# A change to a kernel

A Trainium2 kernel in raw Bass. Each change is traced through the code before it is run; then its result is given, and at the end why.

## The reference

~~~python
import numpy as np
import jax
import jax.numpy as jnp
def _softmax(x, axis=-1):
    return jax.nn.softmax(x, axis=axis)
def _gelu(x):
    return jax.nn.gelu(x, approximate=True)
def _silu(x):
    return jax.nn.silu(x)
def _sigmoid(x):
    return jax.nn.sigmoid(x)
def _layernorm(x, axis=-1, eps=1e-05):
    m = jnp.mean(x, axis=axis, keepdims=True)
    v = jnp.var(x, axis=axis, keepdims=True)
    return (x - m) / jnp.sqrt(v + eps)
def _scatter_add(tgt, idx, src, axis=0):
    return tgt.at[idx].add(src)
def _segment_sum(src, seg, n):
    return jax.ops.segment_sum(src, seg, n)
kernel_name = 'mk_seq_preln_d1_jaxref_r4_45ac32'
def setup_inputs(seed: int=0):
    np.random.seed(seed)
    _w = jnp.asarray
    def _L0_attn_setup():
        import jax, jax.numpy as jnp
        import numpy as np
        B, T, D, N = (2, 512, 256, 16)
        DT_RANK = 64
        def _selective_scan(A_bar, B_bar, C):
            def step(h, inputs):
                a_t, b_t, c_t = inputs
                h = a_t * h + b_t
                y_t = jnp.einsum('bdn,bn->bd', h, c_t)
                return (h, y_t)
            h0 = jnp.zeros(A_bar.shape[:1] + A_bar.shape[2:], dtype=A_bar.dtype)
            xs = (jnp.moveaxis(A_bar, 1, 0), jnp.moveaxis(B_bar, 1, 0), jnp.moveaxis(C, 1, 0))
            _, ys = jax.lax.scan(step, h0, xs)
            return jnp.moveaxis(ys, 0, 1)
        key = jax.random.key(seed)
        ks = jax.random.split(key, 8)
        x = jax.random.normal(ks[0], (B, T, D), dtype=jnp.float32)
        W_B = jax.random.normal(ks[1], (N, D), dtype=jnp.float32) / np.sqrt(D)
        W_C = jax.random.normal(ks[2], (N, D), dtype=jnp.float32) / np.sqrt(D)
        W_dt1 = jax.random.normal(ks[3], (DT_RANK, D), dtype=jnp.float32) / np.sqrt(D)
        W_dt2 = jax.random.normal(ks[4], (D, DT_RANK), dtype=jnp.float32) / np.sqrt(DT_RANK)
        dt_min, dt_max = (0.001, 0.1)
        u = jax.random.uniform(ks[5], (D,), dtype=jnp.float32)
        dt_init = jnp.clip(jnp.exp(u * (np.log(dt_max) - np.log(dt_min)) + np.log(dt_min)), 0.0001, None)
        b_dt2 = dt_init + jnp.log(-jnp.expm1(-dt_init))
        a = jax.random.uniform(ks[6], (N,), dtype=jnp.float32) * 0.5 + 0.5
        log_A = jnp.broadcast_to(jnp.log(a)[None, :], (D, N)).copy()
        D_skip = jnp.ones((D,), dtype=jnp.float32)
        return {'x': x, 'W_B': W_B, 'W_C': W_C, 'W_dt1': W_dt1, 'W_dt2': W_dt2, 'b_dt2': b_dt2, 'log_A': log_A, 'D_skip': D_skip}
    _L0_attn_in = _L0_attn_setup()
    def _L0_ffn_setup():
        import jax, jax.numpy as jnp
        import numpy as np
        B, S, D, E, H = (4, 512, 256, 8, 1024)
        key = jax.random.key(seed)
        ks = jax.random.split(key, 7)
        scale_d = 1.0 / np.sqrt(D)
        scale_h = 1.0 / np.sqrt(H)
        return {'x': jax.random.normal(ks[0], (B, S, D), dtype=jnp.float32), 'Wr': jax.random.uniform(ks[1], (D, E), jnp.float32, -scale_d, scale_d), 'br': jnp.zeros((E,), jnp.float32), 'W1': jax.random.uniform(ks[2], (E, D, H), jnp.float32, -scale_d, scale_d), 'b1': jax.random.uniform(ks[3], (E, H), jnp.float32, -scale_d, scale_d), 'W2': jax.random.uniform(ks[4], (E, H, D), jnp.float32, -scale_h, scale_h), 'b2': jax.random.uniform(ks[5], (E, D), jnp.float32, -scale_h, scale_h)}
    _L0_ffn_in = _L0_ffn_setup()
    _d = {'L0_attn_x': _L0_attn_in['x'], 'L0_attn_W_B': _L0_attn_in['W_B'], 'L0_attn_W_C': _L0_attn_in['W_C'], 'L0_attn_W_dt1': _L0_attn_in['W_dt1'], 'L0_attn_W_dt2': _L0_attn_in['W_dt2'], 'L0_attn_b_dt2': _L0_attn_in['b_dt2'], 'L0_attn_log_A': _L0_attn_in['log_A'], 'L0_attn_D_skip': _L0_attn_in['D_skip'], 'L0_ffn_Wr': _L0_ffn_in['Wr'], 'L0_ffn_br': _L0_ffn_in['br'], 'L0_ffn_W1': _L0_ffn_in['W1'], 'L0_ffn_b1': _L0_ffn_in['b1'], 'L0_ffn_W2': _L0_ffn_in['W2'], 'L0_ffn_b2': _L0_ffn_in['b2']}
    _x0 = _d['L0_attn_x']
    _d['L0_attn_x'] = jax.random.normal(jax.random.fold_in(jax.random.key(seed), 1), (2, 2048, 256), dtype=_x0.dtype)
    del _x0
    return _d
def reference(L0_attn_x, L0_attn_W_B, L0_attn_W_C, L0_attn_W_dt1, L0_attn_W_dt2, L0_attn_b_dt2, L0_attn_log_A, L0_attn_D_skip, L0_ffn_Wr, L0_ffn_br, L0_ffn_W1, L0_ffn_b1, L0_ffn_W2, L0_ffn_b2):
    def _L0_attn_ref(x, W_B, W_C, W_dt1, W_dt2, b_dt2, log_A, D_skip):
        import jax, jax.numpy as jnp
        import numpy as np
        B, T, D, N = (2, 512, 256, 16)
        DT_RANK = 64
        def _selective_scan(A_bar, B_bar, C):
            def step(h, inputs):
                a_t, b_t, c_t = inputs
                h = a_t * h + b_t
                y_t = jnp.einsum('bdn,bn->bd', h, c_t)
                return (h, y_t)
            h0 = jnp.zeros(A_bar.shape[:1] + A_bar.shape[2:], dtype=A_bar.dtype)
            xs = (jnp.moveaxis(A_bar, 1, 0), jnp.moveaxis(B_bar, 1, 0), jnp.moveaxis(C, 1, 0))
            _, ys = jax.lax.scan(step, h0, xs)
            return jnp.moveaxis(ys, 0, 1)
        B_t = jnp.einsum('btd,nd->btn', x, W_B)
        C_t = jnp.einsum('btd,nd->btn', x, W_C)
        dt_raw = jnp.einsum('btr,dr->btd', jnp.einsum('btd,rd->btr', x, W_dt1), W_dt2) + b_dt2
        dt = jax.nn.softplus(dt_raw)
        A = -jnp.exp(log_A)
        A_bar = jnp.exp(dt[..., None] * A[None, None])
        dB = (A_bar - 1.0) / (A[None, None] + 1e-08)
        B_bar = dB * x[..., None] * B_t[:, :, None, :]
        y = _selective_scan(A_bar, B_bar, C_t)
        return y + D_skip * x
    def _L0_ffn_ref(x, Wr, br, W1, b1, W2, b2):
        import jax, jax.numpy as jnp
        import numpy as np
        B, S, D, E, H = (4, 512, 256, 8, 1024)
        route_logits = jnp.einsum('bsd,de->bse', x, Wr) + br
        routing_weights = jax.nn.softmax(route_logits, axis=-1)
        selected_expert = jnp.argmax(routing_weights, axis=-1)
        num_experts = W1.shape[0]
        out = jnp.zeros_like(x)
        for e in range(num_experts):
            h = jax.nn.gelu(jnp.einsum('bsd,dh->bsh', x, W1[e]) + b1[e], approximate=False)
            y = jnp.einsum('bsh,hd->bsd', h, W2[e]) + b2[e]
            out = jnp.where((selected_expert == e)[..., None], y, out)
        return out
    x = L0_attn_x
    x = x + _L0_attn_ref(_layernorm(x, axis=-1), L0_attn_W_B, L0_attn_W_C, L0_attn_W_dt1, L0_attn_W_dt2, L0_attn_b_dt2, L0_attn_log_A, L0_attn_D_skip)
    x = x + _L0_ffn_ref(_layernorm(x, axis=-1), L0_ffn_Wr, L0_ffn_br, L0_ffn_W1, L0_ffn_b1, L0_ffn_W2, L0_ffn_b2)
    return x
_drawn_inputs = setup_inputs
def setup_inputs(seed=0):
    import zlib
    import numpy as np
    out = dict(_drawn_inputs(seed))
    spreads = {'L0_attn_D_skip': (1.0, 0.2), 'L0_ffn_br': (0.0, 0.1)}
    factors = {'L0_ffn_b1': 8.0, 'L0_ffn_b2': 6.951}
    for name, (base, spread) in spreads.items():
        noise = np.random.default_rng([zlib.crc32(name.encode()), seed]).standard_normal(out[name].shape)
        drawn = base * np.exp(spread * noise) if base else spread * noise
        out[name] = jnp.asarray(drawn.astype(out[name].dtype))
    for name, factor in factors.items():
        out[name] = (out[name] * factor).astype(out[name].dtype)
    return out
~~~

## The kernel

This version passes the check below. Parts that the changes do not touch are left out, as marked.

~~~python
from contextlib import ExitStack
from itertools import accumulate
import numpy as np
import concourse.bass as bass
from concourse import mybir
F32 = mybir.dt.float32
BF16 = mybir.dt.bfloat16
U32 = mybir.dt.uint32
ALU = mybir.AluOpType
ACT = mybir.ActivationFunctionType
AX = mybir.AxisListType
P = 128
B, T, D = 2, 2048, 256
N = 16
R = 64
E, H = 8, 1024
ROWS = B * T
TC = 512
NC = T // TC
NQ = B * NC
TI = TC // P
# ... lines 22 to 28 stand in the diff
NT = NQ * TI
KEPT = [m // N % NC < NC - 1 for m in range(N * NQ)]
# ... lines 31 to 33 left out
HALF = P // 2
BAND = 2 * (HALF + 1)
NR, NA, NH, NHC, NCS, NW, NB = 3, 4, 8, 8, 3, 4, 6
CBD = 2 * N + R
CS = 32
FULL = ROWS // P
SPLIT = (27, 29, 31, 33)
MT = FULL + len(SPLIT)
ENTRIES = FULL + 2 * len(SPLIT)
ROUND = float(2 ** 23)
SURE = -(-(BATCHES[0][1] * TC - E * (P - 1)) // P)
HEAD = 12
LOOPED = 24
LEVELS = BATCHES[0][1] * TI
CAP = ROWS // P
FAR_A, FAR_B = E * CAP, 2 * E * CAP + 1
FAR = float(ROWS)
# ... lines 51 to 55 left out
for _name, _w in SMALL.items():
    OFF[_name] = (_at, _at + _w)
    _at += _w
SW = _at
# ... lines 60 to 68 stand in the diff
    if q + 1 < NQ:
        at = {1: [("cbt", q)], 3: [("xn0", q + 1), ("xn1", q + 1)], 4: [("bcd_a", q + 1)], 5: [("bcd", q + 1)],
              6: [("brow", q + 1)], 7: [("dt2_0", q + 1)], 10: [("dt2_1", q + 1), ("vlast", q + 1)], 13: [("u_a", q)],
              14: [("u01", q), ("u23", q)]}
        if q:
# ... lines 74 to 81 stand in the diff
TAIL = (("rank", BATCHES[1][1] - 1),) + LATE[:4] + (("spread", 1),) + LATE[4:]
HOP, BANK, BEFORE, READ = {}, {}, {}, {}
_read = {"free": 0, "freev": 0}
_on = [None, None, None]
for _hop in ([(name, 0) for name in FIRST] + [x for q in range(NQ) for _, some in sorted(hops(q).items()) for x in some if x[0] not in PARTS]
             + list(TAIL)):
    _name, _q = _hop
    HOP[_hop] = len(HOP)
    BANK[_hop] = 2 if _hop in LATE else int(_name in ODD) if len(BANK) >= len(FIRST) else FIRST_BANK[len(BANK)]
    BEFORE[_hop], _on[BANK[_hop]] = _on[BANK[_hop]], _hop
    if _name in ("dt2_0", "dt2_1"):
# ... lines 93 to 102 stand in the diff
        READ[_hop] = ("slot", [b for _, b in BATCHES].index(_q + 1) + 1)
    else:
        _by = "freev" if _name in ("u01", "u23") else "free"
        _read[_by] += 1
        READ[_hop] = (_by, _read[_by])
# ... lines 108 to 122 left out
def wait_alone(eng, sem, value, met):
    value = value if isinstance(value, int) else eng.to_reg(value)
    eng.wait_ge(met, 1)
    eng.wait_ge(sem, value)
# ... lines 127 to 136 left out
def entry(t, half=0):
# ... lines 138 to 143 left out
def build(nc, x, small, w1, w2, b2, out):
    with ExitStack() as ctx:
        def sb(name, shape, dt=F32):
            return ctx.enter_context(nc.sbuf_tensor(name, shape, dt))
        def ps(name, shape):
            return ctx.enter_context(nc.psum_tensor(name, shape, F32))
        def sem(name):
            return ctx.enter_context(nc.semaphore(name))
# ... lines 152 to 158 stand in the diff
            lo, hi = OFF[name]
            return sm[:, lo + a:(hi if b is None else lo + b)]
        ident = col("ident")
        w1_sb = sb("w1_sb", [P, KD, E * H])
        w2_sb = sb("w2_sb", [P, E * KH * D])
# ... lines 164 to 169 left out
        def x_ahead(q):
            half, at = divmod((q - 1) * TI * D, E * H)
# ... lines 172 to 202 left out
        dts = [sb(f"dt{b}", [P, KD * TC]) for b in range(B)]
        mag = sb("mag", [P, KD * TC])
        bcds = sb("bcd", [P, TC])
        bcd = bcds[0:CBD + 1, :]
        hlast = [sb(f"hlast{b}", [P, ITEMS]) for b in range(B)]
        z = [sb(f"z{h}", [P, TC]) for h in range(KD)]
        cbt = z[0][:, 0:P]
# ... lines 210 to 229 left out
        lg = sb("lg", [P, NT, E])
        onehot = sb("onehot", [P, 4 * TI, E], BF16)
# ... lines 232 to 238 stand in the diff
        yo = [CbX[:, i * D:(i + 1) * D] for i in range(4)]
        mrow = [bcds[:, :], mag[:, 0:2 * D], mag[:, 2 * D:4 * D], Csbs[:, H:H + 2 * D]]
        b1c = [sb(f"b1c{i}", [P, KH]) for i in range(4)]
        gcol = [sb(f"gcol{i}", [P, 1], U32) for i in range(4)]
        ocol = [sb(f"ocol{i}", [P, 1], U32) for i in range(4)]
# ... lines 244 to 247 left out
        red = col("tri", 32, 33)
# ... lines 249 to 256 left out
        gsp = [sb(f"gsp{i}", [P, 1], U32) for i in range(len(SPLIT))]
        hs = xnrTs[:, :]
        w2c = row[:, :, :].rearrange("p i d -> p (i d)")
        pairs = tail[:, 256:256 + E]
# ... lines 261 to 270 stand in the diff
        where = sb("where", [P, 3, most])
# ... lines 272 to 283 left out
        YY = ps("YY", [P, 1024])
        def spot(name, q):
            return (misc[0][:, :], misc[1][:, :], YY[:, 512:1024])[BANK[name, q]]
# ... lines 287 to 306 left out
        s_pconst = sem("gpsimd_constants_built")
# ... lines 308 to 313 left out
        s_full = sem("shared_bank_filled")
# ... lines 315 to 317 left out
        s_C = [sem(f"C_spread{i}") for i in range(NB)]
# ... lines 319 to 340 left out
        s_pe = sem("exponentials")
# ... lines 342 to 352 stand in the diff
        s_tab = sem("table_steps")
# ... lines 354 to 378 left out
        def _(eng):
# ... lines 380 to 388 left out
            def store_C(q):
                wait_read(eng, "bcd", q)
                eng.dma_start(c_rows[q % 2], bcd[0:N, :]).then_inc(s_crow, 16)
            def spread_C(m):
# ... lines 393 to 395 left out
                if m >= NB:
                    wait(eng, s_hc, vector_before(last_use(m - NB) + 1))
                    wait(eng, s_Cs, pool_before(last_use(m - NB) + 1))
                eng.dma_start(Cb[m % NB], c_rows[q % 2, n:n + 1, :].to_broadcast([P, TC]))\
                   .then_inc(s_C[m % NB], 16)
            def chunk(q):
                for n in range(N):
# ... lines 403 to 406 left out
                    if n == 4 and 0 < q and q + 1 < NQ:
                        eng.wait_ge(s_wv, ITEMS * q)
                        wait_read(eng, "u23", q - 1)
                        load_x(q + 1)
                    if n == 12 and q + 1 < NQ:
                        store_C(q + 1)
# ... lines 413 to 420 stand in the diff
                   .then_inc(s_ahead[q - 1], 16)
            def load_weights(i):
                if i in (0, KD * SOON):
                    eng.wait_ge(s_varx, 1 + i // (KD * SOON))
                if i < KD * E:
                    h, e = i % KD, i // KD
                    eng.dma_start(w1_sb[:, h, e * H:(e + 1) * H], w1[:, h, e * H:(e + 1) * H]).then_inc(s_w, 16)
# ... lines 428 to 437 stand in the diff
            def refill_rings():
                end = ITEMS * NQ
                for g in range(end - 2 * NHC, end + 4):
# ... lines 441 to 446 left out
                    if g < end and place(g)[2]:
                        c = place(g)[0] * N + place(g)[1]
                        if c + NB >= N * NQ and CT + c % NB < RINGS:
                            wait(eng, s_hc, vector_before(g + 1))
                            wait(eng, s_Cs, pool_before(g + 1))
                            refill(CT + c % NB)
                    if g < end and pooled(g) and pool_before(g) + NH >= POOL_BEFORE[-1]:
                        eng.wait_ge(s_hcp, pool_before(g) + 1)
                        refill(HB + pool_before(g) % NH)
# ... lines 456 to 463 stand in the diff
            eng.wait_ge(s_full, 1)
# ... lines 465 to 471 left out
        def _(eng):
            eng.memset(ones_bf[:, :], 1.0).then_inc(s_pconst, 1)
            eng.memset(zeros, 0.0).then_inc(s_pconst, 1)
            eng.memset(mhalf[:, :], -0.5).then_inc(s_pconst, 1)
            eng.memset(eps[:, :], EPS).then_inc(s_pconst, 1)
# ... lines 477 to 483 stand in the diff
            own = {"n": 0}
# ... lines 485 to 498 left out
            def start_ahead(group, q0, q1):
                tiles = slice((q0 - 1) * TI, (q1 - 1) * TI)
                eng.wait_ge(s_varx, group)
# ... lines 502 to 515 left out
            def row_products(q, b):
                wait_read(eng, "brow", q)
                if q:
                    eng.wait_ge(s_full, HOP["cbt", q - 1] + 1)
                eng.tensor_tensor(cbrow[:, :, 0:N], brow[b][:, :, 0:N], brow[b][:, :, N:2 * N], ALU.mult)\
                   .then_inc(s_cb, 1)
                eng.tensor_tensor(blast[:, :], brow[b][:, TI - 1, N:2 * N], col("last").to_broadcast([P, N]), ALU.mult)\
                   .then_inc(s_cb, 1)
            def make_band(pair):
# ... lines 525 to 527 left out
                eng.tensor_tensor(bands[pair % NR].rearrange("p i (t s) -> p i t s", s=2),
                                  col("band").unsqueeze(1).unsqueeze(3).to_broadcast([P, TI, HALF + 1, 2]),
                                  brow[q % B][:, :, N + 2 * p:N + 2 * p + 2].unsqueeze(2)
                                  .to_broadcast([P, TI, HALF + 1, 2]), ALU.mult).then_inc(s_R, 1)
# ... lines 532 to 537 left out
            def make_hc(g):
                i = pool_before(g)
                eng.wait_ge(s_h, g + 1)
# ... lines 541 to 552 stand in the diff
                    m = N * q + n
                    if m % 2 == 0 and m // 2 + 2 < N // 2 * NQ:
# ... lines 555 to 566 left out
                        rstd_ahead(n - 10 + SOON)
                    if n == 9 and not last:
# ... lines 569 to 580 stand in the diff
                        b1_copy(t, t)
            def gather(t, u, r):
                if isinstance(t, int) and t in (0, SURE):
                    eng.wait_ge(s_ids, 1 if t == 0 else 2)
                    eng.wait_ge(s_store, 16 * (BATCHES[0][1] if t == 0 else NQ))
                listed = BATCHES[0][1] * TC if isinstance(t, int) and t < SURE else ROWS
                if split(t):
                    index = gsp[SPLIT.index(t)]
                    wait_alone(eng, s_gsp, 1, s_pconst)
                else:
# ... lines 591 to 593 left out
                    eng.tensor_copy(index[:, :], ids[:, bass.ds(c, 1)]).then_inc(s_gcol, 1)
                    wait_alone(eng, s_gcol, entry(t) + 1, s_pconst)
                eng.indirect_dma_start(
                    out=mrow[u], out_offset=None, in_=token_rows[0:listed, :],
                    in_offset=bass.IndirectOffsetOnAxis(ap=index[:, :], axis=0),
                    bounds_check=listed - 1, oob_is_err=False).then_inc(s_row[u], 16)
            def b1_copy(t, u):
# ... lines 601 to 605 left out
                eng.tensor_copy(b1c[u][:, :], sm[:, bass.ds(e * KH + OFF["b1"][0], KH)]).then_inc(s_b1, 1)
            def put(t, u):
                wait_alone(eng, s_yo, t + 1, s_pconst)
                eng.indirect_dma_start(
                    out=outrows, out_offset=bass.IndirectOffsetOnAxis(ap=ocol[u][:, :], axis=0),
                    in_=yo[u], in_offset=None,
                    bounds_check=ROWS - 1, oob_is_err=False).then_inc(s_out[u], 16)
# ... lines 613 to 784 left out
        def _(eng):
            def u_product(k, q):
                at = spot("u23" if k % 2 else "u01", q)[:, k // 2 * D:(k // 2 + 1) * D]
                return eng.matmul(at, cbt[CS * k:CS * k + N + 1, :], table_of_u[CS * k:CS * k + N + 1, :],
                                  start=True, stop=True)
            def fill(name, q):
                b = q % B
                if name == "u_a":
                    wait_read(eng, *BEFORE["u01", q])
                    wait_read(eng, *BEFORE["u23", q])
                    if q == NQ - 1:
                        eng.wait_ge(s_first, 1)
                    wait_read(eng, "cbt", q)
                    for k in range(2):
# ... lines 799 to 807 stand in the diff
                if name in ("xn0", "xn1"):
# ... lines 809 to 812 left out
                    for i in range(TI):
                        mm = eng.transpose(to[:, i * P:(i + 1) * P], xin[b][:, i, h * P:(h + 1) * P], ident)
                elif name in ("bcd_a", "bcd"):
                    h = int(name == "bcd")
                    wait_read(eng, f"xn{h}", q)
                    mm = eng.matmul(to[0:CBD, :], col("wcd", h * CBD, (h + 1) * CBD), xnT[h],
# ... lines 819 to 821 left out
                elif name == "brow":
                    wait_read(eng, "bcd", q)
                    for i in range(TI):
                        mm = eng.transpose(to[:, i * 2 * N:(i + 1) * 2 * N], bcd[0:2 * N, i * P:(i + 1) * P],
                                           ident[0:2 * N, 0:2 * N])
                elif name in ("dt2_0", "dt2_1"):
                    h = int(name[-1])
                    wait_read(eng, "bcd", q)
                    mm = eng.matmul(to[:, :], col("wdt2", h * P, (h + 1) * P)[0:CBD + 1, :], bcd[:, :], start=True,
                                    stop=True)
                elif name == "vlast":
                    eng.wait_ge(s_cb, 2 * q + 2)
                    for h in range(KD):
                        mm = eng.matmul(to[:, h * N:(h + 1) * N], xin[b][:, TI - 1, h * P:(h + 1) * P], blast[:, :],
                                        start=True, stop=True)
                elif name == "cbt":
                    eng.wait_ge(s_cb, 2 * q + 1)
                    mm = eng.transpose(to[:, 0:P], cbrow[:, :, :].rearrange("p i n -> p (i n)"), ident)
                elif name in ("u01", "u23"):
                    eng.wait_ge(s_ua, q + 1)
                    mm = u_product(2 + int(name == "u23"), q)
                elif name in ("xnr0", "xnr1"):
                    h = int(name[-1])
                    eng.wait_ge(s_xn2, q + 1)
                    for i in range(TI):
                        mm = eng.transpose(to[:, i * P:(i + 1) * P], row[:, i, h * P:(h + 1) * P], ident)
                elif name == "route":
                    wait_read(eng, "routeT", q)
                    mm = eng.transpose(to[:, 0:P], routed, ident)
                elif name == "routeT":
                    wait_read(eng, "xnr1", q)
                    for h in range(KD):
                        for i in range(TI):
                            mm = eng.matmul(to[CS * i:CS * (i + 1), 0:P], col("wr", h * CS, (h + 1) * CS),
                                            xnrT[h][:, i * P:(i + 1) * P], start=(h == 0), stop=(h == KD - 1))
                elif name == "rank":
                    batch = READ[name, q][1] - 1
                    tiles = (q + 1 - BATCHES[batch][0]) * TI
                    chosen = onehot[:, 0:tiles, :].rearrange("p i e -> p (i e)")
                    totals = to[:, 128:128 + (tiles + 1) * E].rearrange("p (e i) -> p i e", i=tiles + 1)
# ... lines 862 to 874 stand in the diff
                            mm = eng.matmul(to[:, 0:E * CAP], mark_p[j][:, part, :], mark_c[j],
                                            start=(j == 0 and part == 0), stop=(j == tiles - 1 and part == 1))
                elif name == "shift":
                    wait_read(eng, "spread", 2)
                    mm = eng.matmul(to[HALF:P, 0:E * CAP], ident[0:HALF, 0:HALF], listed[0:HALF, :],
                                    start=True, stop=True)
                elif name == "turn":
                    for t in range(2):
                        eng.wait_ge(s_row[t], 16)
                        for h in range(KD):
                            mm = eng.transpose(to[:, t * D + h * P:t * D + (h + 1) * P], mrow[t][:, h * P:(h + 1) * P],
                                               ident)
                mm.then_inc(s_full, 1)
            def make_w(m, part):
# ... lines 889 to 891 left out
                x_rows, band, to = xin[m // N % B], bands[pair % NR], unit(m)
# ... lines 893 to 1079 left out
        def _(eng):
            own = {"ln": 0, "rt": 0, "tab": 0}
            sems = {"ln": s_ln, "rt": s_rt, "tab": s_tab}
            def done(ins, kind):
                ins.then_inc(sems[kind], 1)
                own[kind] += 1
                eng.wait_ge(sems[kind], own[kind])
# ... lines 1087 to 1094 left out
                ins.then_inc(s_var[which], 1)
            def ln1_stats(q, tiles):
# ... lines 1097 to 1107 stand in the diff
            ln1_stats(0, range(TI))
            aggregate(0, 0)
            eng.wait_ge(s_rs[0], 1)
            for i in range(2):
                ins = eng.tensor_scalar(xin[0][:, i, :], xin[0][:, i, :], rs[0][:, i:i + 1], nm[0][:, i:i + 1], ALU.mult,
# ... lines 1113 to 1116 left out
            done(eng.tensor_scalar(negA[:, :], negA[:, :], -1.0, None, ALU.mult), "tab")
            done(eng.tensor_scalar(invA[:, :], negA[:, :], 1e-8, None, ALU.add), "tab")
            eng.reciprocal(invA[:, :], invA[:, :]).then_inc(s_const, 1)
            eng.wait_ge(s_const, 1)
            eng.wait_ge(s_pconst, 6)
            eng.tensor_copy(invA4[:, :, :, 0:N], invA[:, :].rearrange("p (h n) -> p h n", h=KD).unsqueeze(2)
                            .to_broadcast([P, KD, TI, N])).then_inc(s_const, 1)
            eng.tensor_copy(tri_bf[:, :], col("tri")).then_inc(s_const, 1)
# ... lines 1125 to 1198 left out
                done(eng.tensor_reduce(top, mine, AX.X, ALU.max), "rt")
                eng.tensor_tensor(mine, mine, top.unsqueeze(2).to_broadcast([P, TI, E]), ALU.subtract)\
                   .then_inc(s_lg, 1)
            def choose(batch, part):
# ... lines 1203 to 1211 left out
                if part == 0:
                    wait_read(eng, *(("u01", q1), ("u01", q1), ("route", NQ - 1))[batch])
                    eng.wait_ge(s_pe, q1)
                    done(eng.tensor_reduce(top, mine, AX.X, ALU.add), "rt")
                    done(eng.reciprocal(top, top), "rt")
                elif part == 1:
                    done(eng.tensor_tensor(mine, mine, over_e(top), ALU.mult), "rt")
                    done(eng.tensor_reduce(top, mine, AX.X, ALU.max), "rt")
                elif part == 2:
                    done(eng.tensor_tensor(found, mine, over_e(top), ALU.is_equal), "rt")
                    done(eng.tensor_tensor(found, found, less8, ALU.mult), "rt")
                else:
                    done(eng.tensor_reduce(top, found, AX.X, ALU.min), "rt")
                    eng.tensor_tensor(onehot[:, 0:tiles, :], over_e(top), less8, ALU.is_equal).then_inc(s_oh, 1)
            def place_tokens(batch, parts=(0, 1)):
# ... lines 1227 to 1231 left out
                slotf = ranks[:, 288:288 + tiles]
                before = col("e_base").unsqueeze(2) if batch == 0 else run[batch - 1][:, :, (q0 - BATCHES[batch - 1][0]) * TI:(q0 - BATCHES[batch - 1][0]) * TI + 1]
                if 0 in parts:
                    eng.wait_ge(s_full, HOP["rank", q1 - 1] + 1)
# ... lines 1236 to 1238 left out
                    done(eng.tensor_copy(totals[:, :, 0:1], before), "rt")
                    done(eng.tensor_tensor_scan(runs[batch], keep,
                                                ranks[:, 128:128 + (tiles + 1) * E], 0.0, ALU.mult, ALU.add), "rt")
                if 1 not in parts:
                    return
# ... lines 1244 to 1252 stand in the diff
                done(eng.tensor_scalar(column, column, ROUND, None, ALU.subtract), "rt")
                eng.scalar_tensor_tensor(row_at, column, float(-P), slotf, ALU.mult, ALU.add).then_inc(s_slot, 1)
                eng.wait_ge(s_slot, batch + 1)
            def mark(batch, some):
                row_at, column = where[:, 0, :], where[:, 1, :]
                for j in some:
# ... lines 1259 to 1263 left out
                    eng.tensor_scalar(mark_c[j], counted[:, :], column[:, j:j + 1], None,
                                      ALU.is_equal).then_inc(s_mark, 1)
            def join(batch):
                if batch == 1:
                    eng.wait_ge(s_ids, 1)
                    eng.wait_ge(s_store, 16 * NQ)
# ... lines 1270 to 1276 stand in the diff
            def first_table(step):
                part = misc[1]
# ... lines 1279 to 1285 left out
                if step == 0:
                    wait_read(eng, "u01", NQ - 2)
                    done(eng.tensor_copy(cnt, run[0][:, :, LEVELS]), "tab")
# ... lines 1289 to 1293 left out
                    done(eng.tensor_reduce(full, over, AX.X, ALU.add), "tab")
# ... lines 1295 to 1297 left out
                    done(eng.tensor_scalar(room, full, -1.0, float(CAP), ALU.mult, ALU.add), "tab")
                elif step == 2:
                    done(eng.tensor_copy(tc, kth), "tab")
                    done(eng.tensor_tensor(past, over_k(cum[:, 1:E + 1]), tc.unsqueeze(2).to_broadcast([P, SURE, E]),
                                           ALU.is_le), "tab")
                    done(eng.tensor_reduce(te, past, AX.X, ALU.add), "tab")
# ... lines 1304 to 1318 stand in the diff
                    if first:
                        if (j, gap) == (0, 0):
                            eng.wait_ge(s_skip, 1)
                            eng.scalar_tensor_tensor(table_of_u, YY[:, 0:D], col("umask"), table_of_u, ALU.mult, ALU.add)\
# ... lines 1323 to 1340 left out
                    if (j, gap) in (((9, 1), (11, 1)) if last else ((30, 0), (31, 0))):
                        u_times_x(q, int(j in (11, 31)))
                    if q == BATCHES[0][1] and j > 29:
# ... lines 1344 to 1349 stand in the diff
                            first_table(4)
                    if last and (j, gap) == (15, 0):
                        keep_ids()
                    if last and (j, gap) == (28, 1):
                        eng.wait_ge(s_full, HOP["turn", 0] + 1)
                        eng.tensor_copy(z[0][:, :], spot("turn", 0)).then_inc(s_xT, 2)
# ... lines 1356 to 1376 left out
            for k in range(SOON * TI):
# ... lines 1378 to 1384 stand in the diff
                emit(q)
            def copy_W1(t, u):
                wait(eng, s_hps, 2 * t - 2)
                e = eng.value_load(tile_eu[0:1, bass.ds(fetched(t), 1)], min_val=0, max_val=E - 1)
# ... lines 1389 to 1391 left out
            def copy_W2(t):
# ... lines 1393 to 1399 left out
                eng.tensor_copy(w2c, w2_sb[:, bass.ds(e * KH * D, KH * D)]).then_inc(s_w2c, 1)
# ... lines 1401 to 1428 left out
                done(eng.tensor_scalar(cum[:, :], cum[:, :], float(SURE), None, ALU.min), "tab")
                done(eng.tensor_tensor(mine, cum[:, 1:E + 1], cum[:, 0:E], ALU.subtract), "tab")
# ... lines 1431 to 1435 left out
                done(eng.tensor_reduce(pairs, g1, AX.X, ALU.add), "tab")
                done(eng.tensor_tensor(ntile, pairs, mine, ALU.subtract), "tab")
# ... lines 1438 to 1440 left out
                done(eng.tensor_tensor(ntile[:, 0:E - 1], mine[:, 1:E], pairs[:, 0:E - 1], ALU.subtract), "tab")
                done(eng.tensor_scalar(ntile[:, E - 1:E], pairs[:, E - 1:E], -1.0, None, ALU.mult), "tab")
                done(eng.tensor_scalar(ntile, ntile, float(CAP), None, ALU.add), "tab")
# ... lines 1444 to 1447 left out
                done(eng.tensor_reduce(te, g2, AX.X, ALU.add), "tab")
                done(eng.tensor_tensor(g3, g2, over_k(ntile), ALU.mult), "tab")
                done(eng.tensor_reduce(tc, g3, AX.X, ALU.add), "tab")
                done(eng.scalar_tensor_tensor(tc, tc, early[:, 0:1], kth, ALU.add, ALU.add), "tab")
                done(eng.tensor_scalar(tile_cu[:, SURE:FULL], tc[:, 0:FULL - SURE], float(FAR_A), None, ALU.min), "tab")
                done(eng.tensor_scalar(tile_eu[:, SURE:FULL], te[:, 0:FULL - SURE], float(E - 1), None, ALU.min), "tab")
# ... lines 1454 to 1465 left out
                done(eng.tensor_reduce(oe, g1, AX.X, ALU.add), "tab")
                done(eng.tensor_tensor(oe, oe, pairs, ALU.subtract), "tab")
                done(eng.memset(odd_at[:, 0:1], 0.0), "tab")
                done(eng.tensor_tensor_scan(odd_at[:, 1:E + 1], ones, oe, 0.0, ALU.mult, ALU.add), "tab")
                done(eng.tensor_scalar(over, cum[:, E:E + 1], float(SURE - FULL), 0.0, ALU.add, ALU.max), "tab")
                done(eng.scalar_tensor_tensor(index, over.to_broadcast([P, slots]), -2.0, col("tile_no", 0, slots),
                                              ALU.mult, ALU.add), "tab")
                done(eng.tensor_copy(odd_step[:, 0:1], pairs[:, 0:1]), "tab")
                done(eng.tensor_tensor(odd_step[:, 1:E], pairs[:, 1:E], pairs[:, 0:E - 1], ALU.subtract), "tab")
                done(eng.tensor_scalar(odd_step[:, E:E + 1], pairs[:, E - 1:E], -1.0, None, ALU.mult), "tab")
                done(eng.tensor_scalar(odd_step[:, 1:E + 1], odd_step[:, 1:E + 1], float(CAP), None, ALU.add), "tab")
                done(eng.tensor_tensor(g4, odd_at.unsqueeze(1).to_broadcast([P, slots, E + 1]),
                                       index.unsqueeze(2).to_broadcast([P, slots, E + 1]), ALU.is_le), "tab")
                done(eng.tensor_reduce(oe, g4[:, :, 1:E + 1], AX.X, ALU.add), "tab")
                done(eng.tensor_tensor(g5, g4, odd_step.unsqueeze(1).to_broadcast([P, slots, E + 1]), ALU.mult), "tab")
                done(eng.tensor_reduce(oc, g5, AX.X, ALU.add), "tab")
                done(eng.tensor_tensor(turned, g4[:, :, 0], col("turned"), ALU.mult), "tab")
                done(eng.tensor_tensor(oc, oc, turned, ALU.add), "tab")
                done(eng.scalar_tensor_tensor(tc, te, float(E), tc, ALU.is_lt, ALU.mult), "tab")
                done(eng.scalar_tensor_tensor(te, te, float(E), te, ALU.is_lt, ALU.mult), "tab")
                done(eng.tensor_tensor(tile_cu[:, FULL:], tc, oc, ALU.add), "tab")
                done(eng.scalar_tensor_tensor(tile_eu[:, FULL:], oe, float(E - 1), te, ALU.min, ALU.add), "tab")
# ... lines 1488 to 1537 left out
                    eng.tensor_copy(ids[HALF:P, FAR_A + 1:FAR_B], spot("shift", 0)[HALF:P, 0:E * CAP])
# ... lines 1539 to 1561 left out
        ident=np.eye(P, dtype=f), logA=halves(a["attn_log_A"]),
        wr=halves(wr), umask=-(one % CS < N).astype(f)[:, None],
        wcd=halves(np.concatenate([a["attn_W_C"], a["attn_W_B"], a["attn_W_dt1"]]).T), wdt2=wdt2, skip=skip, band=band,
        last=(one == P - 1).astype(f)[:, None],
# ... lines 1566 to 1569 left out
        tok0=(np.arange(NQ)[None, :, None] * TC + np.arange(TI)[None, None, :] * P
              + one[:, None, None]).reshape(P, -1).astype(f),
# ... lines 1572 to 1593 left out
~~~

## The check

Each version is built for the chip and then run in the instruction-level simulator with its race detector on. The run must end, and the outputs must be finite and agree with the reference within bounds. A version can fail by a data race, a semaphore race, a deadlock, NaN or inf, wrong values, a read of memory that it has not written, or a refusal by the build. The simulator fills memory that was never written with NaN and refuses most reads of bytes that still belong to an earlier tile.

## Change 1, to the kernel above

~~~diff
--- before.py
+++ after.py
@@ -22,7 +22,7 @@
 KD = D // P
 KH = H // P
 ITEMS = N * KD
-VECTOR_UNITS = [(1, 6, 9, 12)] + [(5, 8, 12)] * 6 + [(1, 4, 8, 10, 15)]
+VECTOR_UNITS = [(1, 6, 9, 12)] + [(5, 8, 12)] * 4 + [(5, 12)] * 2 + [(1, 4, 8, 10, 15)]
 POOLED = [g // KD % N not in VECTOR_UNITS[g // ITEMS] for g in range(ITEMS * NQ)]
 POOL_BEFORE = [0, *accumulate(POOLED)]
 BATCHES = ((0, 4), (4, 7), (7, 8))
@@ -60,9 +60,9 @@
 FIRST = ("xn0", "xn1", "bcd", "brow", "dt2_0", "dt2_1", "vlast")
 FIRST_BANK = (1, 0, 1, 0, 1, 0, 1)
 SOON = 4
-ODD = ("u01", "xn0", "bcd", "dt2_0", "dt2_1", "rank", "spread")
-PARTS = ("bcd_a", "u_a")
-UNEVACUATED = ("u01", "u23", "route", "rank", "lists", "spread", "shift", "turn") + PARTS
+ODD = ("u01", "xn0", "bcd", "dt2_0", "dt2_1", "rank", "spread", "early0", "early1")
+PARTS = ("bcd_a", "u_a", "early0_a", "early1_a")
+UNEVACUATED = ("u01", "u23", "route", "rank", "early0", "early1", "spread", "shift", "turn") + PARTS
 LATE = (("xnr0", NQ - 1), ("xnr1", NQ - 1), ("routeT", NQ - 1), ("route", NQ - 1), ("rank", NQ - 1), ("spread", 2),
         ("shift", 0))
 def hops(q):
@@ -74,8 +74,11 @@
             at |= {8: [("xnr0", q - 1)], 9: [("xnr1", q - 1)], 11: [("routeT", q - 1)], 12: [("route", q - 1)]}
         if q == BATCHES[0][1] + 1:
             at |= {0: [("rank", BATCHES[0][1] - 1)]}
+        if q == NQ - 2:
+            at[1] = [("early0_a", q)] + at[1]
+            at |= {2: [("early0", q)]}
     else:
-        at = {1: [("cbt", q)], 3: [("u_a", q)], 4: [("u01", q), ("u23", q)], 6: [("lists", 0)],
+        at = {1: [("cbt", q)], 3: [("u_a", q)], 4: [("u01", q), ("u23", q)], 6: [("early1_a", q)], 7: [("early1", q)],
               8: [("xnr0", q - 1)], 9: [("xnr1", q - 1)], 10: [("routeT", q - 1)], 11: [("route", q - 1)],
               13: [("turn", 0)]}
     return at
@@ -93,10 +96,10 @@
         READ[_hop] = ("dt", KD * _q + int(_name[-1]) + 1)
     elif _name == "route":
         READ[_hop] = ("lg", _q + 1)
-    elif _name == "lists":
-        READ[_hop] = ("ids", _q + 1)
-    elif _name in ("spread", "shift"):
-        READ[_hop] = ("spread", _q if _name == "spread" else len(BATCHES))
+    elif _name == "early1":
+        READ[_hop] = ("ids", 1)
+    elif _name in ("early0", "spread", "shift"):
+        READ[_hop] = ("spread", {"early0": 1, "spread": _q + 1, "shift": len(BATCHES) + 1}[_name])
     elif _name == "turn":
         READ[_hop] = ("xT", 2)
     elif _name == "rank":
@@ -152,7 +155,6 @@
         xrows = x.rearrange("b t d -> (b t) d")
         outrows = out.rearrange("b t d -> (b t) d")
         token_rows = nc.dram_tensor("token_rows", [ROWS, 2 * D], F32, kind="Internal").ap()
-        lists = nc.dram_tensor("lists", [E * ROWS, 1], F32, kind="Internal").ap()
         c_rows = nc.dram_tensor("c_rows", [2, N, TC], F32, kind="Internal").ap()
         sm = sb("sm", [P, SW])
         def col(name, a=0, b=None):
@@ -232,7 +234,9 @@
         runs = [stx[:, 0:E * (LEVELS + 1)]] + [sb(f"run{a}", [P, E * ((b - a) * TI + 1)])[:, :]
                                                for a, b in BATCHES[1:]]
         run = [r.rearrange("p (e k) -> p e k", e=E) for r in runs]
-        slotu = sb("slotu", [P, LEVELS], U32)
+        back = sb("back", [P, LEVELS])
+        marks = w2_sb[:, 2 * H:4 * H].rearrange("p (j a c) -> p j a c", a=2, c=P)
+        listed0 = z[1][:, P:2 * P]
         hT = [dts[0][:, :], dts[1][:, :]]
         xT = [z[0][:, 0:D], z[0][:, D:2 * D]]
         w1c = [[xnTs[:, :], xins[0][:, :]], [xins[1][:, :], Csbs[:, 0:H]]]
@@ -261,10 +265,8 @@
         ones = tail[:, 264:264 + E]
         odd_at = tail[:, 272:272 + E + 1]
         odd_step = tail[:, 288:288 + E + 1]
-        lists_in = z[1][:, HALF:HALF + E * CAP]
-        farf = z[1][:, E * CAP:2 * E * CAP]
         ids = sb("ids", [P, FAR_B + 1], U32)
-        most = max(b - a for a, b in BATCHES[1:]) * TI
+        most = max(b - a for a, b in BATCHES) * TI
         listed = row[:, 0, 0:E * CAP]
         counts = dts[0][:, 0:E * CAP]
         counted = sb("counted", [P, E * CAP], BF16)
@@ -342,11 +344,7 @@
         s_rt = sem("routing_steps")
         s_oh = sem("onehot_ready")
         s_slot = sem("slots_ready")
-        s_far = sem("far_filled")
-        s_init = sem("lists_started")
         s_store = sem("token_rows_stored")
-        s_scat = sem("tokens_listed")
-        s_lists = sem("lists_loaded")
         s_mark = sem("tokens_marked")
         s_spread = sem("spread_read")
         s_ids = sem("lists_turned_kept")
@@ -413,8 +411,10 @@
                     if n == 13 and q:
                         store_rows(q - 1)
                     if q == NQ - 1 and n == 9:
-                        load_lists()
-                    if 0 <= N * q + n - NB < 20:
+                        eng.wait_ge(s_full, HOP["early1", q] + 1)
+                        load_weights(18)
+                        load_weights(19)
+                    if 0 <= N * q + n - NB < 18:
                         load_weights(N * q + n - NB)
             def load_ahead(q):
                 eng.dma_start(x_ahead(q), xrows[q * TC:(q + 1) * TC, :].rearrange("(i p) d -> p i d", p=P))\
@@ -428,10 +428,6 @@
                 else:
                     a = (i - KD * E) * H
                     eng.dma_start(w2_sb[:, a:a + H], w2[:, a:a + H]).then_inc(s_w2a, 16)
-            def load_lists():
-                eng.wait_ge(s_scat, 16 * TI * BATCHES[0][1])
-                eng.dma_start(lists_in.rearrange("p (a c) -> p a c", c=P),
-                              lists.rearrange("(a p c) o -> p a (c o)", p=P, c=P)).then_inc(s_lists, 16)
             def refill(i):
                 a = ring_at + i * TC
                 eng.dma_start(w2_sb[:, a:a + TC], w2[:, a:a + TC]).then_inc(s_w2b, 16)
@@ -456,8 +452,6 @@
                     if 0 <= g - 4 - (end - NHC):
                         eng.wait_ge(s_y, g - 4 + 1)
                         refill(HC + (g - 4) % NHC)
-            eng.wait_ge(s_far, 1)
-            eng.dma_start(lists.rearrange("(p c) o -> p (c o)", p=P), farf).then_inc(s_init, 16)
             for q in range(1, SOON + 1):
                 load_ahead(q)
             eng.dma_start(b2_sb[:, band_at:], b2[:, band_at:]).then_inc(s_b2, 16)
@@ -477,7 +471,6 @@
             eng.memset(zero[:, :], 0.0).then_inc(s_pconst, 1)
             eng.memset(row[:, 0, 0:KD * P], 0.0).then_inc(s_pconst, 1)
             eng.memset(cbrow[:, :, :], 0.0).then_inc(s_pconst, 1)
-            eng.memset(z[1][:, :], FAR).then_inc(s_far, 1)
             eng.wait_ge(s_pconst, 7)
             eng.memset(cbrow[:, :, N:N + 1], 1.0).then_inc(s_pconst, 1)
             eng.wait_ge(s_pconst, 8)
@@ -541,12 +534,6 @@
                 eng.wait_ge(s_Cs, i + 1)
                 wait(eng, s_y, g - NHC + 1)
                 eng.tensor_tensor(hc[g % NHC], hb_of(g), Csb[i % NCS][:, :], ALU.mult).then_inc(s_hcp, 1)
-            def enlist(tiles):
-                wait_alone(eng, s_slot, 1, s_pconst)
-                for k in tiles:
-                    eng.indirect_dma_start(
-                        out=lists, out_offset=bass.IndirectOffsetOnAxis(ap=slotu[:, k:k + 1], axis=0),
-                        in_=col("tok0", k, k + 1), in_offset=None).then_inc(s_scat, 16)
             def emit(q):
                 b, first, last = q % B, q == 0, q == NQ - 1
                 for n in range(N):
@@ -569,12 +556,6 @@
                         row_products(q + 1, 1 - b)
                     if n == 5 and not first:
                         rstd(1, q)
-                    if q == NQ - 3 and n > 4 and n % 2:
-                        enlist(((n - 5) // 2,))
-                    if q == NQ - 2 and n % 2:
-                        enlist(((n + 11) // 2,))
-                    if last and n < 2:
-                        enlist((n + 14,))
                     if last and n in (8, 10, 13):
                         t = (8, 10, 13).index(n)
                         gather(t, t, 0)
@@ -799,9 +780,9 @@
                         mm = u_product(k, q)
                     mm.then_inc(s_ua, 1)
                     return
-                part_of = {"bcd_a": "bcd"}.get(name, name)
+                part_of = name.removesuffix("_a")
                 to, before = spot(part_of, q), BEFORE[part_of, q]
-                if before and name not in ("bcd", "u01", "u23"):
+                if before and name not in ("bcd", "u01", "u23", "early0", "early1"):
                     wait_read(eng, *before)
                 if name == "xnr0" and q == NQ - 1:
                     eng.wait_ge(s_z, 2 * NQ)
@@ -862,13 +843,17 @@
                     eng.wait_ge(s_oh, batch + 1)
                     eng.matmul(to[:, 0:tiles * E], tri_bf[:, :], chosen, start=True, stop=True)
                     mm = eng.matmul(totals[:, 1:, :], ones_bf[:, :], onehot[:, 0:tiles, :], start=True, stop=True)
-                elif name == "lists":
-                    eng.wait_ge(s_lists, 16 * (q + 1))
-                    for i in range(E * CAP // P):
-                        mm = eng.transpose(to[:, i * P:(i + 1) * P], lists_in[:, i * P:(i + 1) * P], ident)
+                elif name in ("early0", "early0_a", "early1", "early1_a"):
+                    group, half = int(name[5]), int(not name.endswith("_a"))
+                    for j in range(TI * half, TI * half + TI):
+                        eng.wait_ge(s_mark, 2 * TI * group + j + 1)
+                        mm = eng.matmul(to[:, 0:P], marks[:, j, 0, :], marks[:, j, 1, :], start=(j == 0),
+                                        stop=(j == 2 * TI - 1))
+                    if not half:
+                        return
                 elif name == "spread":
                     tiles = (BATCHES[q][1] - BATCHES[q][0]) * TI
-                    done = (BATCHES[q][0] - BATCHES[1][0]) * TI
+                    done = BATCHES[q][0] * TI
                     for j in range(tiles):
                         eng.wait_ge(s_mark, done + j + 1)
                         for part in range(2):
@@ -1097,11 +1082,22 @@
                 eng.wait_ge(s_x, 16 * (q + 1))
                 for i in tiles:
                     stats(0, i, xin[q % B][:, i, :])
+            def mark_early(k):
+                if k == 2 * TI:
+                    eng.wait_ge(s_full, HOP["early0", NQ - 2] + 1)
+                j = k % (2 * TI)
+                eng.tensor_scalar(marks[:, j, 0, :], counted[:, 0:P], where[:, 0, k:k + 1], back[:, k:k + 1],
+                                  ALU.is_equal, ALU.mult)
+                eng.tensor_scalar(marks[:, j, 1, :].rearrange("p (e c) -> p e c", e=E),
+                                  counted[:, :].rearrange("p (e c) -> p e c", e=E)[:, :, 0:LEVELS],
+                                  where[:, 1, k:k + 1], None, ALU.is_equal).then_inc(s_mark, 1)
             def count():
-                done(eng.memset(counts, 1.0), "rt")
+                done(eng.memset(dts[0][:, 0:FAR_B + 1], 1.0), "rt")
+                done(eng.tensor_scalar(ids[:, :], dts[0][:, 0:FAR_B + 1], 0.0, FAR, ALU.mult, ALU.add), "rt")
                 done(eng.tensor_tensor_scan(counts, counts, counts, -1.0, ALU.mult, ALU.add), "rt")
                 done(eng.tensor_copy(counted[:, :], counts), "rt")
             def count_back():
+                done(eng.tensor_scalar(back[:, :], col("tok0", 0, LEVELS), -float(ROWS), None, ALU.add), "rt")
                 done(eng.tensor_scalar(lane[:, :], col("tok0", NT - 1, NT), -1.0, float(ROWS), ALU.mult, ALU.add), "rt")
             eng.memset(bcd[CBD:CBD + 1, :], 1.0).then_inc(s_ones, 1)
             count()
@@ -1244,9 +1240,6 @@
                 done(eng.tensor_tensor(slot, slot, run[batch][:, :, 0:tiles].rearrange("p e i -> p i e"), ALU.add), "rt")
                 done(eng.tensor_tensor(slot, slot, onehot[:, 0:tiles, :], ALU.mult), "rt")
                 done(eng.tensor_reduce(slotf, slot, AX.X, ALU.add), "rt")
-                if batch == 0:
-                    eng.tensor_copy(slotu[:, :], slotf).then_inc(s_slot, 1)
-                    return
                 row_at, column, sum_at = (where[:, i, 0:tiles] for i in range(3))
                 done(eng.tensor_scalar(sum_at, slotf, 1.0 / P, -(P - 1) / (2.0 * P), ALU.mult, ALU.add), "rt")
                 done(eng.tensor_scalar(column, sum_at, ROUND, None, ALU.add), "rt")
@@ -1270,7 +1263,7 @@
                     wait_read(eng, "xnr1", NQ - 1)
                     done(eng.tensor_copy(listed, ids[:, 0:E * CAP]), "rt")
                 else:
-                    eng.wait_ge(s_spread, 1)
+                    eng.wait_ge(s_spread, 2)
                 eng.wait_ge(s_full, HOP["spread", batch] + 1)
                 eng.tensor_tensor(listed, listed, spot("spread", batch)[:, 0:E * CAP], ALU.subtract)\
                    .then_inc(s_spread, 1)
@@ -1304,15 +1297,19 @@
                 elif step == 3:
                     done(eng.tensor_tensor(past, past, over_k(room), ALU.mult), "tab")
                     done(eng.tensor_reduce(tc, past, AX.X, ALU.add), "tab")
-                    done(eng.memset(red[:, 0:1], FAR), "tab")
                 else:
                     done(eng.tensor_copy(tile_eu[:, 0:SURE], te), "tab")
-                    done(eng.tensor_copy(ids[:, FAR_A:FAR_A + 1], red[:, 0:1]), "tab")
-                    done(eng.tensor_copy(ids[:, FAR_B:FAR_B + 1], red[:, 0:1]), "tab")
                     eng.tensor_tensor(tile_cu[:, 0:SURE], tc, kth, ALU.add).then_inc(s_first, 1)
             def keep_ids():
-                eng.wait_ge(s_full, HOP["lists", 0] + 1)
-                eng.tensor_copy(ids[:, 0:E * CAP], spot("lists", 0)[:, 0:E * CAP]).then_inc(s_ids, 1)
+                eng.wait_ge(s_spread, 1)
+                eng.wait_ge(s_full, HOP["early1", NQ - 1] + 1)
+                eng.tensor_tensor(ids[:, 0:E * CAP].rearrange("p (e c) -> p e c", e=E)[:, :, 0:LEVELS],
+                                  listed0.rearrange("p (e c) -> p e c", e=E),
+                                  spot("early1", NQ - 1)[:, 0:P].rearrange("p (e c) -> p e c", e=E), ALU.add)\
+                   .then_inc(s_ids, 1)
+            def keep_half():
+                eng.wait_ge(s_full, HOP["early0", NQ - 2] + 1)
+                eng.tensor_scalar(listed0, spot("early0", NQ - 2)[:, 0:P], FAR, None, ALU.add).then_inc(s_spread, 1)
             def emit(q):
                 first, last = q == 0, q == NQ - 1
                 def between(j, gap):
@@ -1344,6 +1341,10 @@
                         choose(0, 2 * j + gap - 60)
                     if q == BATCHES[0][1] + 1 and j == 2:
                         place_tokens(0, (gap,))
+                    if q in (NQ - 3, NQ - 2) and gap and j in range(10, 26, 2):
+                        mark_early((q - NQ + 3) * 2 * TI + (j - 10) // 2)
+                    if q == NQ - 2 and (j, gap) == (5, 0):
+                        keep_half()
                     if q == NQ - 2 and j > 29:
                         first_table(2 * j + gap - 60)
                         if (j, gap) == (31, 1):
@@ -1378,7 +1379,6 @@
                 stats_ahead(k)
             aggregate_ahead(0, SOON * TI)
             eng.wait_ge(s_pconst, 8)
-            eng.wait_ge(s_init, 16)
             eng.wait_ge(s_const, 3)
             dt_add(0, 0)
             for q in range(NQ):
~~~

### Trace

1. The hunks, in order.
   - `VECTOR_UNITS`: chunks 5 and 6 lose vector unit 8.
   - `ODD`, `PARTS`, `UNEVACUATED`, `hops`, `READ`: "lists" leaves; "early0" (q=6, n=1 and 2) and "early1" (q=7, n=6 and 7) enter on bank 1. s_spread is renumbered 1 to 4.
   - DRAM `lists`, `slotu`, `lists_in`, `farf`, s_far, s_init, s_scat and s_lists go.
   - New: `back`, `marks` = w2_sb columns 2048 to 4095, `listed0` = z[1] columns 128 to 255. `most` grows from 12 to 16.
   - Sync queue: weights 18 and 19 move to q=7, n=9, behind early1. `load_lists` and the FAR store go.
   - Pool: the FAR memset and `enlist` go.
   - PE: early branches; `done = BATCHES[q][0] * TI`.
   - Vector: `mark_early`, an `ids` fill, `back`, batch 0 through the row/column path, `keep_half`, a new `keep_ids`, and no s_init wait.

2. Shapes. H=1024, so `marks` is 2048 fp32 columns = 8 x 2 x 128. E*LEVELS = 8*16 = 128 = P, so the second mark fills 128 columns. `back` holds 16 columns and k runs 0 to 15. FAR_B+1 = 514 and dts[0] has 1024 columns. SBUF growth is 48 bytes for `where`; `back` replaces `slotu`.

3. Are the values right? `counted` is a scan from -1 over ones: 0 to 255, exact in bf16. Its [e, 0:16] view holds 32e+c, which is slot//128 when the expert base is 4096e. Each mark row carries tok-4096, and the matmul places it at (row, e*16+c). `keep_half` adds FAR=4096 and `keep_ids` adds group 1. A slot filled in group 0 gives tok, one filled in group 1 gives 4096+tok-4096, and an empty one stays 4096. Batch 0 has 2048 tokens, so c is below 16. Columns 16 to 31, FAR_A and FAR_B get 4096 from the `ids` fill in `count()`, which replaces the deleted `red` copies.

4. Does batch 0 keep its s_slot count? The deleted `slotu` copy incremented once; now `scalar_tensor_tensor(row_at, ...)` increments once and vector waits for 1. That operation is also the last reader of `slotf`, so the rank bank is released no earlier than its last read.

5. s_mark. At q=5, j=10,12,...,24, k=0..7 bring it to 8; at q=6, k=8..15 bring it to 16. early0_a waits 1 to 4, early0 5 to 8, early1_a 9 to 12, early1 13 to 16. Batch 1 spread starts from done=16 and batch 2 from 28. Every target has its producer, with the same single incrementing engine.

6. Reuse of `marks`. k=8 rewrites slot 0 only after `eng.wait_ge(s_full, HOP["early0", NQ - 2] + 1)`. That increment rides on the last matmul of the group, and the Trainium skill, on TensorE, says matmuls complete in program order. The first `tensor_scalar` of a pair carries no increment; the second, on the same in-order vector queue, does.

7. Do weights collide with `marks`? `load_weights(18)` and `(19)` have a = 2H and 3H, exactly `marks`. The main loop now stops at `< 18`, and the two loads wait for s_full of early1, after the last read. The s_w2a total is still four loads. `ring_at` is defined in a left-out line.

8. Bank 1, chunk 6. BEFORE early0 is u01 of q=5, and `early0_a` does that wait through `wait_read(eng, *before)`. The second half is exempt, as are the second matmuls of "bcd". `start` is set only at j=0 and `stop` only at j=7. Between the halves PE issues cbt, which is bank 0, so no other start clears the open group. The next bank 1 hop, xn0 of 7 at n=3, waits for s_spread 1 from `keep_half` at (5,0). Vector at j=5 works on n=2, whose units PE has already issued: no cycle.

9. Bank 1, chunk 7. u01 is read at (9,1); early1_a at n=6 waits for that through freev. `keep_ids` at (15,0) is n=7, and early1 is issued at n=7 with all marks ready since q=6. `first_table` scratches misc[1] at q=6, j=30 and 31, and u_a of q=7 waits s_first. early1 follows u01 there. The next bank 1 hop is rank in the tail, behind s_ids 1. Sync at n=9 waits for PE n=7, which needs vector near j=13, already supplied with C.

10. s_spread. early0 gives 1, join(1) gives 2, join(2) waits 2 and gives 3, and shift is 4 in `READ`. `wait_read(eng, "spread", 2)` now asks for 3, matching. Waits by name follow READ.

11. Does removing s_init lose an order? It protected the DRAM list before the scatters and the FAR bytes in z[1]. Both the list and those bytes are gone, and pool's s_slot wait went with `enlist`. Gather still waits s_ids, now raised by vector after `keep_ids`.

12. Is `listed0` kept from q=6 (5,0) to q=7 (15,0)? This spans more than a chunk, so any per-chunk write to z[1][:, 128:256] would replace it. Besides `listed0`, the removed `farf` and the FAR memset, printed users of z are cbt in z[0], xT in z[0], and the old lists in z[1] columns 64 to 319. The old lists were transposed after u23's read at (11,1), so `u_times_x(7, 1)` left those columns alone. xT sits in z[0] from (28,1), so the last YY evacuation does not land in z[0] either. The other writers of z[1] in chunk 6 are in left-out lines; nothing else printed writes those columns there.

13. Chunks 5 and 6 moving one unit to pool changes only POOLED counts; `pool_before` and `vector_before` derive from it.

14. Weighing. Counts, banks, values and weight timing close. The riskiest new access is `keep_ids` reading `listed0` more than a chunk after `keep_half` wrote it; on the printed lines only `keep_half` writes those columns, and `eng.wait_ge(s_spread, 1)` orders the read. An unseen chunk-6 write of those columns would show as wrong values if it is ordered against both accesses, and as a data race if it is not. The forecast is a pass, with that reservation.

Verdict before the run: it passes the check (chance of passing: 60 in 100).

### Result

The version produced NaN or inf.

~~~text
output 0 (2, 2048, 256): relative error nan (under 2e-2 is asked for); farthest at (0, 6, 0): nan for 1.1184154748916626; 8192 of 1048576 elements are not finite
~~~

## Trying a fix

The message counts 8192 non-finite elements: 32 rows of D = 256. Change 1 sends batch 0 through the `column` arithmetic, so expert 0's first slots reach it. `sum_at` is slot/128 - 127/256, negative for slots 0 to 63. Just below `ROUND` = 2^23, fp32 spacing is 0.5, not 1. Slots 0 to 31 give at most -65/256, so adding and subtracting `ROUND` leaves -0.5; slot 32 gives -63/256 and becomes 0. Column -0.5 equals no entry of `counted`, so those 32 tokens are never marked. Their slots keep FAR = 4096, `put` skips them, and their output rows likely stay NaN. A repair can make spacing 1 on both sides of the constant. Changing `ROUND` serves the add and the subtract together. Later batches likely started beyond these slots.

~~~diff
--- before.py
+++ after.py
@@ -41,5 +41,5 @@
 MT = FULL + len(SPLIT)
 ENTRIES = FULL + 2 * len(SPLIT)
-ROUND = float(2 ** 23)
+ROUND = float(3 * 2 ** 22)
 SURE = -(-(BATCHES[0][1] * TC - E * (P - 1)) // P)
 HEAD = 12
~~~

At 3 * 2^22 the fp32 spacing is 1 in both directions, so every offset, within 127/256 of its integer, rounds to slot//128, including column 0. No value lies on a tie, and no space, wait or count changes. The count of exactly 32 rows leaves little room for a further loss of listed tokens. Remaining risks are an unseen use of `ROUND` or finite errors that the NaN hid. Chance of passing: 93 in 100.

The patched version passed the check.

The run confirms that changing `ROUND` alone turns the NaN result into a pass; the patched version was not run on a chip. The patch cures the fault: the same two instructions now give whole columns from slot 0 on. It adds no wait and gives up no part of the change. Two remarks, that the output rows stay NaN and that later batches start beyond these slots, were marked likely and rest partly on left-out lines.

## Why change 1 failed

The rule is fp32 spacing: adding and subtracting a constant is sure to round a value to the nearest integer only if the sum stays where the spacing is 1. The Trainium skill, on VectorE, gives its compute as FP32. `ROUND` at 2^23 meets this only for inputs that are not negative.

Before the change, batch 0 left by `slotu` and `return`. Batches 1 and 2 continue expert 0's slots after batch 0's count, which protects them if that count is at least 32.

A chip would also leave 32 rows unwritten, by the same arithmetic; not run.

The trace in hindsight. Step 3 went wrong. It says the mark column is "slot//128" and "A slot filled in group 0 gives tok", without evaluating the lines that compute it. Step 4 visited the deleted `slotu` branch but counted only its s_slot increment. That branch carried batch 0 past the rounding, and the trace never asked what values would now reach it.

The printed lines suffice: `done(eng.tensor_scalar(sum_at, slotf, 1.0 / P, -(P - 1) / (2.0 * P), ALU.mult, ALU.add), "rt")`, then `column` plus `ROUND`, with `ROUND = float(2 ** 23)`. The values of `e_base` are in left-out lines; with the base of 4096e that step 3 takes, expert 0 starts at slot 0, and the count of 32 rows agrees. Slot 0 is the value to put through them. It is new to this path, because batch 0 is the first to fill expert 0.

The reservation of steps 12 and 14 about `listed0` is not the fault: the patched version leaves those lines alone and passes. The deciding order and counts in steps 5, 6 and 7 hold. Step 14 repeats the error of step 3: it lists the values among the things that close, and they do not.

To carry over. When a change sends a new range of values through an add-and-subtract rounding trick, evaluate it at the smallest new value. With 2^23 as the constant, any negative input can drop the sum into a binade with spacing 0.5, and the result need not come out an integer.
